# Patch and text embedding, top-k attention, two-stage routed expert products

A Trainium2 kernel in raw Bass, and a series of changes to it. Each change is traced through the code, then its result is given.

The kernel embeds image patches and text into 32 sequences of 68 tokens, runs attention that keeps the largest scores, and then routes 17 tiles of 128 tokens to four of 128 experts in two successive stages. The first expert product runs over 49 groups of four tiles from `slots_x`; the second is split by `PARTS` into two runs of groups that read `slots_g` and write `slots_y`. In both, TensorE turns a tile into `turn_bank`, VectorE copies it to `m_xT`, TensorE multiplies into `bank[2 + t]`, and ScalarE copies the product out and stores it. Indirect DMAs move rows between token order and slot order, and weighted sums on VectorE are interleaved with the turn copies. Counting semaphores such as `m_turn1`, `m_xt1`, `m_mm1`, `m_done1`, `h_in{d}` and `spread{d}` order every buffer's reuse.

## The inputs

The reference program's inputs, by name, type and shape:

~~~text
x: float32 [32, 3, 96, 96]
x_txt: int32 [32, 32]
L0_tok_W: float32 [192, 3840]
L0_tok_b: float32 [192]
L0_tok_gamma: float32 [192]
L0_tok_beta: float32 [192]
L0_txt_weight: float32 [50257, 192]
L0_attn_qkv_w: float32 [576, 192]
L0_attn_qkv_b: float32 [576]
L0_attn_proj_w: float32 [192, 192]
L0_attn_proj_b: float32 [192]
L0_ffn_f_know: float32 [128, 192, 128]
L0_ffn_r_know: float32 [128, 128, 192]
L0_ffn_W_fk: float32 [192, 64]
L0_ffn_b_fk: float32 [64]
L0_ffn_W_rk: float32 [192, 64]
L0_ffn_b_rk: float32 [64]
L0_ffn_emb_fk: float32 [128, 64]
L0_ffn_emb_rk: float32 [128, 64]
~~~

## The kernel

This version passes the check below. Parts that the changes do not touch are left out, as marked.

~~~python
from contextlib import ExitStack
import numpy as np
import concourse.bass as bass
from concourse import mybir
F32 = mybir.dt.float32
BF16 = mybir.dt.bfloat16
I32 = mybir.dt.int32
U32 = mybir.dt.uint32
U16 = mybir.dt.uint16
ALU = mybir.AluOpType
ACT = mybir.ActivationFunctionType
AX = mybir.AxisListType
BATCH, CHANNELS, IMAGE, PATCH = 32, 3, 96, 16
D = 192
HALF = D // 2
HALO = 2 * (IMAGE // PATCH) + 2
GRID = IMAGE // PATCH
NPATCH = GRID * GRID
NTEXT = 32
S = NPATCH + NTEXT
T = BATCH * S
QUADS = BATCH // 4
BLOCK_F = 8 * 8 * CHANNELS
HEADS, HD, TOPK = 12, 16, 32
HH = HEADS // 2
ROWS = HH * S // 4
EPS = 1e-5
SCALE = 0.25
TAKEN = -3.0e38
GAP = 2.0 ** -27
MARK = 3.0e38
NE, R, DS, K4 = 128, 128, 64, 4
P = 128
NT = T // P
SPILL = T * K4 // P
TILES = SPILL + NE
SLOTS = TILES * P
HALVED = P // 2
PARTS = ((0, 7), (7, NT))
SPILLS = (SPILL,) + tuple((end - first) * P * K4 // HALVED for first, end in PARTS)
SPILL_AT = (0, SPILLS[0], SPILLS[0] + SPILLS[1])
PART_ROWS = ((NE + SPILLS[1]) * HALVED, (NE + SPILLS[2]) * HALVED)
PT = HEADS * (HD + 1)
FIRST, LAST = 4, 24
N_ZERO = 28
ZERO_W = TILES * D // N_ZERO
ZERO_G = tuple(-(-n // (P * 7)) * 7 * R // N_ZERO for n in PART_ROWS)
GROUP = 4
GROUPS = TILES // GROUP
MAIN = NE // GROUP
PART_GROUPS = (PART_ROWS[0] // (GROUP * P), PART_ROWS[1] // (GROUP * P))
PART_MAIN = NE * HALVED // (GROUP * P)
FIRST_GROUP = (0, PART_GROUPS[0])
DEPTH = 4
AHEAD = 2
R_CHUNK = 8
def build(nc, a_x, l_x, text_ids, w_shift_a, w_shift_l, w_mid_a, w_mid_l, tok_vec, tok_bias, vocab,
          w_qkv, qk_bias, row_vec, w_proj, f_know, r_know, w_route, route_bias, emb, out):
    ctx = ExitStack()
    with ctx:
        def sb(name, shape, dt=F32):
            return ctx.enter_context(nc.sbuf_tensor(name, shape, dt))
        sem = {}
        def S_(name):
            sem[name] = ctx.enter_context(nc.semaphore(name))
        def dram(name, shape, dt=F32):
            return nc.dram_tensor(name, shape, dt, kind="Internal").ap()
# ... lines 68 to 76 left out
        ones_b = sb("ones_b", [P, P], BF16)
        upper_f = sb("upper_f", [P, P])
        upper_in = sb("upper_in", [P, P])
        eps_col = sb("eps_col", [P, 1])
        minus_half = sb("minus_half", [P, 1])
        minus_one = sb("minus_one", [P, 1])
        gap_col = sb("gap_col", [P, 1])
        half_cols = sb("half_cols", [P, 2])
        iota_e = sb("iota_e", [P, NE])
        iota_t = sb("iota_t", [P, max(SPILLS)])
        head_mask = sb("head_mask", [HALF, HH])
        early = sb("early", [P, 38 * D])
        wa = early[:, 0:16 * D].rearrange("p (s d) -> p s d", d=D)
        wl = early[:, 16 * D:24 * D].rearrange("p (s d) -> p s d", d=D)
        wma = early[:, 24 * D:28 * D].rearrange("p (s d) -> p s d", d=D)
        wml = early[:, 28 * D:30 * D].rearrange("p (s d) -> p s d", d=D)
        text = early[:, 30 * D:38 * D].rearrange("p (s d) -> p s d", d=D)
        m_w = early[:, 0:DEPTH * GROUP * 2 * P].rearrange("p (g t f) -> p g t f", g=DEPTH, t=GROUP)
        m_x = early[:, DEPTH * GROUP * 2 * P:DEPTH * GROUP * (2 * P + D)].rearrange("p (g t f) -> p g t f", g=DEPTH, t=GROUP)
# ... lines 96 to 188 left out
        bank = [ctx.enter_context(nc.psum_tensor(f"bank{i}", [P, 512], F32)) for i in range(8)]
# ... lines 190 to 215 left out
        def own16(b, par):
            return b * 8 + (16 - 8 * par)
# ... lines 218 to 225 left out
        def pair(b, m, ahead):
            return (b - m % 2) // 2 + ahead
        def quad(b, m, ahead):
            return (b - m) // 4 + ahead
        def is_static(b):
            return isinstance(b, int)
        def runs(b, lo, hi):
            return not is_static(b) or lo <= b <= hi
        def route_in_turn(step):
            for i in range(-3, NT):
                step(i)
        def part_of(i):
            return 0 if i < PARTS[0][1] else 1
        def own(i, par, each):
            return i * (each // 2) + (each - each // 2 * par)
# ... lines 241 to 252 left out
        def in_turn(d, n=NT):
            return len(range(d, n, DEPTH))
        def own_d(j, d, each):
            return j * (each // DEPTH) + (each - each // DEPTH * d)
        class Steps:
            def __init__(self, eng, name, per_tile):
                self.eng, self.sem, self.per, self.at, self.base = eng, sem[name], per_tile, per_tile, 0
            def start(self, i):
                assert self.at == self.per, self.at
                self.base, self.at = i * self.per, 0
            def done(self, ins):
                ins.then_inc(self.sem, 1)
                self.at += 1
            def wait(self):
                self.eng.wait_ge(self.sem, self.base + self.at)
        def logits_of(i):
            return bank[(2, 5, 6, 7)[i % 4]][:, 0:2 * NE].rearrange("p (r n) -> p r n", r=2)
        h0_pairs = h0.rearrange("(q s) d -> q s d", s=S)
        @block.sync
        def _(sp):
            sp.dma_start(ids[:], text_ids).then_inc(sem["ids_in"], 16)
            def load_images(p):
                sp.wait_ge(sem["emb_mm"], p)
                sp.dma_start(xa[:], a_x[p] if is_static(p) else a_x[bass.ds(p, 1)].squeeze(0)).then_inc(sem["x_in"], 16)
                sp.dma_start(xl[:], l_x[p] if is_static(p) else l_x[bass.ds(p, 1)].squeeze(0)).then_inc(sem["x_in"], 16)
# ... lines 278 to 282 left out
            def store_patches(p):
                sp.wait_ge(sem["emb_done"], p + 1)
                for j in range(2):
                    row = (2 * p + j) * S
                    sp.dma_start(h0[bass.ds(row, NPATCH), :], tok2[j * NPATCH:(j + 1) * NPATCH, :]).then_inc(sem["emb_out"], 16)
            def load_h0(b, par):
                sp.wait_ge(sem["emb_out"], 32 * (b // 2 + 1) if is_static(b) else (b - par) * 16 + 32)
                if runs(b, 2, BATCH):
                    sp.wait_ge(sem["ln_done"], b - 1)
                sp.dma_start(hb[:, par, :], h0[bass.ds(b * S, S), :]).then_inc(sem[f"hb_in{par}"], 16)
            def load_residual(b, par):
                if runs(b, 2, BATCH):
                    sp.wait_ge(sem["hbp_done"], b - 1)
                sp.dma_start(hbr[:, par, :], h0[bass.ds(b * S, S), :]).then_inc(sem[f"hbr_in{par}"], 16)
# ... lines 297 to 305 left out
            def store_text(g):
                for j in range(4):
                    sp.dma_start(h0_pairs[4 * g + j, NPATCH:S, :], text[32 * j:32 * j + 32, g, :]).then_inc(sem["text_out"], 16)
# ... lines 309 to 319 left out
            def store_h1(b, par):
                sp.wait_ge(sem["h1_done"], b + 1)
                sp.dma_start(h1[bass.ds(b * S, S), :], h1b[:, par, :]).then_inc(sem[f"h1_out{par}"], 16)
            slots_flat = slots_x.rearrange("(p s) d -> p (s d)", p=P)
            slots_g_flat = [rows.rearrange("(p s) d -> p (s d)", p=P) for rows in slots_g]
            def slot(b, m):
# ... lines 326 to 330 left out
                if runs(b, 2, BATCH - 3):
                    sp.dma_start(slots_flat[:, bass.ds((b - 2) * ZERO_W, ZERO_W)], zero[:]).then_inc(sem["slots_zeroed"], 16)
                    for g, width in enumerate(ZERO_G):
                        sp.dma_start(slots_g_flat[g][:, bass.ds((b - 2) * width, width)], zero[:, 0:width]).then_inc(sem["slots_zeroed"], 16)
                if runs(b, 3, BATCH + 1):
                    store_h1(b - 3, 1 - par)
# ... lines 337 to 346 left out
            def load_h1(i):
                if i >= DEPTH:
                    sp.wait_ge(sem["t_norm"], i - DEPTH + 1)
                sp.dma_start(t_h[:, i % DEPTH, :], h1[i * P:(i + 1) * P, :]).then_inc(sem[f"t_in{i % DEPTH}"], 16)
# ... lines 351 to 358 left out
            for i in range(DEPTH, NT):
                load_h1(i)
            def load_spill(matrices, rows, j, d):
                numbers = nc.values_load_multi_w_load_instructions(
                    tile_e[0:1, bass.ds((j - MAIN) * GROUP, GROUP)], engines=[mybir.EngineType.SP], min_val=0, max_val=NE - 1,
                    skip_runtime_bounds_check_because="tile_e is a count of matrices, cut off at NE - 1")[1]
                for t, e in enumerate(numbers):
                    sp.dma_start(m_w[0:rows, d, t:t + 1, 0:matrices.shape[2]],
                                 matrices[:, bass.ds(e, 1), :]).then_inc(sem[f"m_over{d}"], 16)
            def load_first(j, d, spill):
                if not is_static(j) or j >= DEPTH:
                    sp.wait_ge(sem["m_mm0"], (j - DEPTH + 1) * GROUP)
                if spill:
                    load_spill(f_know, HALF, j, d)
# ... lines 373 to 376 left out
            sp.wait_ge(sem["slots_known0"], NT)
            sp.wait_ge(sem["sent0"], 16 * K4 * 9)
            sp.wait_ge(sem["sent1"], 16 * K4 * 8)
            sp.wait_ge(sem["m_mm0"], TILES)
            for e in range(0, NE, R_CHUNK):
                sp.dma_start(r_all[:, e:e + R_CHUNK, :], r_know[:, e:e + R_CHUNK, :]).then_inc(sem["r_in"], 16)
            out_rows = out.rearrange("b s d -> (b s) d")
            def load_res(i):
                if i >= 2:
                    sp.wait_ge(sem["summed2"], i - 1)
                sp.dma_start(t_h[:, i % 2, :], h1[i * P:(i + 1) * P, :]).then_inc(sem[f"res_in{i % 2}"], 16)
            load_res(0)
            load_res(1)
            for i in range(NT):
                sp.wait_ge(sem["summed2"], i + 1)
                sp.dma_start(out_rows[i * P:(i + 1) * P, :], g_sum[:, i % DEPTH, :]).then_inc(sem[f"out_done{i % DEPTH}"], 16)
                if i + 2 < NT:
                    load_res(i + 2)
            for d in range(DEPTH):
                sp.wait_ge(sem[f"out_done{d}"], 16 * in_turn(d))
        @block.gpsimd
        def _(pool):
            nc.gpsimd.memset(ident[:], 0.0)
            nc.gpsimd.memset(minus_half[:], -0.5)
            nc.gpsimd.memset(minus_one[:], -1.0)
            nc.gpsimd.memset(half_cols[:], 0.5)
            nc.gpsimd.memset(gap_col[:], TAKEN * GAP)
            nc.gpsimd.memset(eps_col[:], EPS)
# ... lines 405 to 418 left out
            nc.gpsimd.affine_select(out=upper_in[:], in_=upper_in[:], compare_op=ALU.is_ge, fill=0.0, base=0,
                                    pattern=[[1, P]], channel_multiplier=-1)
            nc.gpsimd.affine_select(out=head_mask[:], in_=head_mask[:], compare_op=ALU.is_ge, fill=0.0, base=0,
                                    pattern=[[-HD, HH]], channel_multiplier=1).then_inc(sem["c_select"], 1)
            pool.wait_ge(sem["c_select"], 1)
            nc.gpsimd.affine_select(out=head_mask[:], in_=head_mask[:], compare_op=ALU.is_ge, fill=0.0, base=HD - 1,
                                    pattern=[[HD, HH]], channel_multiplier=-1)
            nc.gpsimd.iota(iota_e[:], pattern=[[1, NE]], base=0, channel_multiplier=0,
                           allow_small_or_imprecise_dtypes=True)
            nc.gpsimd.iota(iota_t[:], pattern=[[1, max(SPILLS)]], base=0, channel_multiplier=0,
                           allow_small_or_imprecise_dtypes=True).then_inc(sem["consts"], 1)
            pool.wait_ge(sem["ids_in"], 16)
            for g in range(8):
                nc.gpsimd.indirect_dma_start(text[:, g, :], None, vocab,
                                             bass.IndirectOffsetOnAxis(ids[:, g:g + 1], 0)).then_inc(sem["text_in"], 16)
            def residual(b, par):
                pool.wait_ge(sem[f"hbr_in{par}"], own16(b, par))
                if runs(b, 2, BATCH):
                    pool.wait_ge(sem["h1_done"], b - 1)
                nc.gpsimd.tensor_tensor(hbp[:, par, :], hbr[:, par, :], row_b[0:S, 1, :], ALU.add).then_inc(sem["hbp_done"], 1)
            def spread(b, par):
                pool.wait_ge(sem["qk_copied"], b + 1)
                if runs(b, 1, BATCH):
# ... lines 442 to 447 left out
            def embed_rstd(p):
                n = 2 * NPATCH
                pool.wait_ge(sem["emb_aggr"], p + 1)
                nc.gpsimd.tensor_tensor(tmv[:, 2:3], tmv[:, 1:2], eps_col[0:n, :], ALU.add).then_inc(sem["emb_eps"], 1)
                pool.wait_ge(sem["emb_eps"], p + 1)
                nc.gpsimd.tensor_tensor(tmv[:, 3:4], tmv[:, 2:3], minus_half[0:n, :], ALU.pow).then_inc(sem["emb_rstd"], 1)
            def embed_affine(p):
# ... lines 455 to 458 left out
                if runs(p, 1, BATCH):
                    pool.wait_ge(sem["emb_out"], p * 32)
                nc.gpsimd.tensor_tensor(tok2[:], tok[:], tok_row[0:n, 1, :], ALU.add).then_inc(sem["emb_done"], 1)
            def rstd(b):
                n = mv.shape[0]
                pool.wait_ge(sem["ln_aggr"], b + 1)
                nc.gpsimd.tensor_tensor(mv[:, 4:5], mv[:, 0:1], minus_one[0:n, :], ALU.mult)
                nc.gpsimd.tensor_tensor(mv[:, 2:3], mv[:, 1:2], eps_col[0:n, :], ALU.add).then_inc(sem["ln_eps"], 1)
                pool.wait_ge(sem["ln_eps"], b + 1)
                nc.gpsimd.tensor_tensor(mv[:, 3:4], mv[:, 2:3], minus_half[0:n, :], ALU.pow).then_inc(sem["ln_eps2"], 1)
# ... lines 469 to 480 left out
            def slot(b, m):
                par = m % 2
                if runs(b, 1, BATCH):
                    pool.wait_ge(sem["gap_done"], b)
                    if runs(b, 3, BATCH):
                        pool.wait_ge(sem["pt_mm"], 2 * b - 4)
                    nc.gpsimd.tensor_tensor(sc1[:, 1 - par], work[:, 1 - par], tru[:, 1 - par], ALU.add).then_inc(sem["masked"], 1)
                if runs(b, 0, BATCH - 2):
                    spread(b + 1, 1 - par)
# ... lines 490 to 503 left out
            def t_rstd(i):
                mv2 = t_mv[:, i % 2, :]
                pool.wait_ge(sem["t_aggr"], i + 1)
                if i >= 2:
                    pool.wait_ge(sem["t_norm"], i - 1)
                nc.gpsimd.tensor_tensor(mv2[:, 1:2], mv2[:, 1:2], eps_col[:], ALU.add).then_inc(sem["t_eps"], 1)
                pool.wait_ge(sem["t_eps"], i + 1)
                nc.gpsimd.tensor_tensor(mv2[:, 2:3], mv2[:, 1:2], minus_half[:], ALU.pow).then_inc(sem["t_rstd"], 1)
# ... lines 512 to 526 left out
            def t_step(i):
                if i + 3 < NT:
                    t_rstd(i + 3)
                if 0 <= i + 1 < NT:
                    t_one_hot(i + 1)
# ... lines 532 to 547 left out
            def spread_sums(i):
                pool.wait_ge(sem["summed1"], i + 1)
                for k in range(K4):
                    nc.gpsimd.indirect_dma_start(slots_g[part_of(i)], bass.IndirectOffsetOnAxis(s_all[:, 1, i, k:k + 1], 0),
                                                 g_sum[:, i % DEPTH, 0:R], None).then_inc(sem[f"spread{i % DEPTH}"], 16)
            def load_rows(j, d):
                if not is_static(j) or j >= DEPTH:
                    pool.wait_ge(sem["m_turn0"], (j - DEPTH + 1) * GROUP)
                nc.gpsimd.dma_start(m_x[:, d], slots_x[bass.ds(j * (GROUP * P), GROUP * P), :].rearrange(
                    "(p t) d -> p t d", p=P)).then_inc(sem[f"m_in{d}"], 16)
# ... lines 558 to 578 left out
        def _(act):
# ... lines 580 to 593 left out
            def embed_copy(p):
                act.wait_ge(sem["emb_turned"], p + 1)
                act.wait_ge(sem["emb_done"], p)
                nc.scalar.activation(tok[:], ps_vp[0:2 * NPATCH, D:2 * D], ACT.Copy).then_inc(sem["emb_copied"], 1)
# ... lines 598 to 614 left out
            def scale(b, par):
                act.wait_ge(sem["ln_rstd"], b + 1)
                if runs(b, 1, BATCH):
                    act.wait_ge(sem["xt_mm"], b)
                nc.scalar.activation(xn[:], hb[:, par, :], ACT.Identity, bias=mv[:, 5:6], scale=mv[:, 3:4]).then_inc(sem["ln_done"], 1)
# ... lines 620 to 629 left out
            def copy_pt(b, g):
                act.wait_ge(sem["pt_mm"], b * 2 + g + 1)
                if g == 0 and runs(b, 1, BATCH):
                    act.wait_ge(sem["o_mm"], b)
                nc.scalar.activation(pT[:, g, :], ps_pt[0:S, 0:HH * S], ACT.Copy).then_inc(sem["pt_copied"], 1)
# ... lines 635 to 667 left out
            def t_norm(i):
                act.wait_ge(sem[f"t_in{i % DEPTH}"], 16 * (i // DEPTH + 1))
                act.wait_ge(sem["t_shift"], i + 1)
                nc.scalar.activation(xn_all[:, i, :], t_h[:, i % DEPTH, :], ACT.Identity, bias=t_mv[:, i % 2, 3:4],
                                     scale=t_mv[:, i % 2, 2:3]).then_inc(sem["t_norm"], 1)
            def t_turned(i):
                act.wait_ge(sem["t_turn"], i + 1)
                if i >= 1:
                    act.wait_ge(sem["t_qmm"], i)
                nc.scalar.activation(t_xT[:], bank[0][0:HALF, 0:2 * P].rearrange("p (c s) -> p c s", c=2), ACT.Copy).then_inc(sem["t_xt"], 1)
            def t_query(i):
                act.wait_ge(sem["t_qmm"], i + 1)
                if i >= 1:
                    act.wait_ge(sem["t_logit"], i)
                nc.scalar.activation(t_q[:], bank[1][:, 0:P], ACT.Identity, bias=rt_b[:, 0:1]).then_inc(sem["t_qd"], 1)
            def t_exped(i):
                act.wait_ge(sem["t_marked"], i + 1)
# ... lines 685 to 690 left out
            def t_placed(i):
                act.wait_ge(sem["t_pos"], i + 1)
                nc.scalar.activation(place[:, i], bank[3 + i % 2][:, 0:2 * NE].rearrange("p (r n) -> p r n", r=2), ACT.Copy).then_inc(sem["t_placed"], 1)
            def t_step(i):
                if 0 <= i + 2 < NT:
# ... lines 696 to 707 left out
            def keep_first(j, d):
                if not is_static(j) or j >= DEPTH:
                    act.wait_ge(sem[f"m_out{d}"], own_d(j - DEPTH, d, 16))
                for t in range(GROUP):
                    act.wait_ge(sem["m_mm0"], j * GROUP + t + 1)
                    nc.scalar.activation(m_yh[:, d, t, :], bank[2 + t][:, 0:R], ACT.Copy).then_inc(sem["m_done0"], 1)
                act.wait_ge(sem["m_done0"], (j + 1) * GROUP)
                act.dma_start(slots_h[bass.ds(j * (GROUP * P), GROUP * P), :].rearrange("(p t) d -> p t d", p=P),
# ... lines 716 to 723 left out
            for d in range(DEPTH):
                act.wait_ge(sem[f"m_out{d}"], 16 * in_turn(d, GROUPS))
            def load_sums(g, j):
                d = j % DEPTH
                if j >= DEPTH:
                    act.wait_ge(sem["m_turn1"], (j - DEPTH + 1) * GROUP)
                act.dma_start(m_h[:, d], slots_g[g][(j - FIRST_GROUP[g]) * GROUP * P:(j - FIRST_GROUP[g] + 1) * GROUP * P, :].rearrange("(p t) d -> p t d", p=P)).then_inc(sem[f"h_in{d}"], 16)
            def keep_second(g, j):
                d = j % DEPTH
                if j >= DEPTH:
                    act.wait_ge(sem[f"m_out{d}"], 16 * (in_turn(d, GROUPS) + j // DEPTH))
                for t in range(GROUP):
                    act.wait_ge(sem["m_mm1"], j * GROUP + t + 1)
                    nc.scalar.activation(m_y[:, d, t, :], bank[2 + t][:, 0:D], ACT.Copy).then_inc(sem["m_done1"], 1)
                act.wait_ge(sem["m_done1"], (j + 1) * GROUP)
                act.dma_start(slots_y[g][(j - FIRST_GROUP[g]) * GROUP * P:(j - FIRST_GROUP[g] + 1) * GROUP * P, :].rearrange("(p t) d -> p t d", p=P),
                              m_y[:, d]).then_inc(sem[f"m_out{d}"], 16)
            for g, (first, end) in enumerate(PARTS):
                act.wait_ge(sem["summed1"], end)
                for d in range(DEPTH):
                    act.wait_ge(sem[f"spread{d}"], 16 * K4 * in_turn(d, end))
                stop = FIRST_GROUP[g] + PART_GROUPS[g]
                for j in range(FIRST_GROUP[g], FIRST_GROUP[g] + DEPTH):
                    load_sums(g, j)
                for j in range(FIRST_GROUP[g], stop):
                    keep_second(g, j)
                    if j + DEPTH < stop:
                        load_sums(g, j + DEPTH)
        @block.tensor
        def _(pe):
            def embed(p, k):
                if k == 0:
                    pe.wait_ge(sem["x_in"], (p + 1) * 32)
                    pe.wait_ge(sem["emb_bias"], p)
                e = k // 2
                half = ps_eo[0:HALF, e * 4 * NPATCH:(e + 1) * 4 * NPATCH]
                for a in range(2 * (k % 2), 2 * (k % 2) + 2):
                    for c in range(4):
                        nc.tensor.matmul(half, wa[:, 4 * a + c, e * HALF:(e + 1) * HALF],
                                         xa[:, :, a:a + 2 * GRID - 1:2, c:c + 2 * GRID - 1:2],
                                         start=(a == 0 and c == 0), stop=False)
                    for c in range(2):
                        last = nc.tensor.matmul(half, wl[:, 2 * a + c, e * HALF:(e + 1) * HALF],
                                                xl[:, :, a:a + 2 * GRID - 1:2, c:c + GRID],
                                                start=False, stop=(a == 3 and c == 1))
                if k == 3:
                    last.then_inc(sem["emb_mm"], 1)
# ... lines 771 to 859 left out
            pe.wait_ge(sem["emb_scaled"], 1)
            nc.tensor.transpose(bank[5][:, 0:P], emb_s[:].rearrange("p r d -> p (r d)"), ident[:]).then_inc(sem["emb_flip"], 1)
            pe.wait_ge(sem["emb_ready"], 1)
            embed_turn(0, 0, 0)
# ... lines 864 to 904 left out
            def t_query(i):
                pe.wait_ge(sem["t_xt"], i + 1)
                if i >= 1:
                    pe.wait_ge(sem["t_qd"], i)
                for c in range(2):
                    last = nc.tensor.matmul(bank[1][:, 0:P], w_rt[:, c, :], t_xT[:, c, :], start=(c == 0), stop=(c == 1))
                last.then_inc(sem["t_qmm"], 1)
            def t_logits(i):
                pe.wait_ge(sem["t_qd"], i + 1)
                if i >= 4:
                    pe.wait_ge(sem["t_exped"], i - 3)
                    pe.wait_ge(sem["t_marked"], i - 3)
                nc.tensor.matmul(logits_of(i).rearrange("p r n -> p (r n)"), t_q[:], emb_t[:], start=True, stop=True).then_inc(sem["t_logit"], 1)
            def t_position(i):
                at = bank[3 + i % 2][:, 0:2 * NE]
                if i < NT:
                    pe.wait_ge(sem["t_hot"], i + 1)
                if i >= 2:
                    pe.wait_ge(sem["t_placed"], i - 1)
                if i == NT:
                    nc.tensor.matmul(bank[3 + NT % 2][:, 2 * NE:3 * NE], ones_b[:], seen_before[:], start=True, stop=True)
                if i >= 1:
                    pe.wait_ge(sem["t_seen"], i)
                    last = nc.tensor.matmul(at, ones_b[:], t_seen[:, i % 2].rearrange("p r n -> p (r n)"), start=True, stop=(i == NT))
                if i < NT:
                    last = nc.tensor.matmul(at, upper_b[:], t_hot[:, i % 3].rearrange("p r n -> p (r n)"), start=(i == 0), stop=True)
                last.then_inc(sem["t_pos"], 1)
            def t_step(i):
                if 0 <= i + 2 < NT:
                    t_turn(i + 2)
                if 0 <= i + 1 < NT:
                    t_logits(i + 1)
                if i >= 0:
                    t_position(i)
                if 0 <= i + 2 < NT:
                    t_query(i + 2)
            route_in_turn(t_step)
            t_position(NT)
            pe.wait_ge(sem["base_steps"], 1)
            pe.wait_ge(sem["t_exped"], NT)
            pe.wait_ge(sem["t_placed"], NT)
            for q, part in enumerate((0, 2, 1)):
                last = nc.tensor.transpose(bank[0][:, q * P:(q + 1) * P], count[:, part, :], ident[:])
            last.then_inc(sem["base_products"], 1)
            pe.wait_ge(sem["base_steps"], 7)
            for q in range(3):
                last = nc.tensor.matmul(bank[1][:, q * NE:(q + 1) * NE], ntile_b[:, q, :], upper_f[:], start=True, stop=True)
            last.then_inc(sem["base_products"], 1)
            nc.tensor.matmul(bank[6][:, 0:3], upper_in[:], ntile[:], start=True, stop=True).then_inc(sem["base_products"], 1)
            pe.wait_ge(sem["base_steps"], 13)
            nc.tensor.matmul(bank[3][:, 0:sum(SPILLS)], ones_f[:], ended[:], start=True, stop=True).then_inc(sem["base_products"], 1)
            def turn_first(j, d, t, spill):
                if t == 0:
                    pe.wait_ge(sem[f"m_in{d}"], own_d(j, d, 16))
                    if spill:
                        pe.wait_ge(sem[f"m_over{d}"], own_d(j - MAIN, d, 16 * GROUP))
                    else:
                        pe.wait_ge(sem[f"m_w{d}"], own_d(j, d, 16))
                if not is_static(j) or j >= 1:
                    pe.wait_ge(sem["m_xt0"], (j - 1) * GROUP + t + 1)
                for c in range(2):
                    last = nc.tensor.transpose(turn_bank[t][0:HALF, c * P:(c + 1) * P], m_x[:, d, t, c:D:2], ident[:])
                last.then_inc(sem["m_turn0"], 1)
            def multiply_first(j, d, t):
                pe.wait_ge(sem["m_xt0"], j * GROUP + t + 1)
                if not is_static(j) or j >= 1:
                    pe.wait_ge(sem["m_done0"], (j - 1) * GROUP + t + 1)
                for c in range(2):
                    last = nc.tensor.matmul(bank[2 + t][:, 0:R], m_xT[0:HALF, t, c * P:(c + 1) * P],
                                            m_w[0:HALF, d, t, c * R:(c + 1) * R], start=(c == 0), stop=(c == 1))
                last.then_inc(sem["m_mm0"], 1)
            def first_product(j, d, spill):
                for t in range(GROUP):
                    if t + AHEAD < GROUP:
                        turn_first(j, d, t + AHEAD, spill)
                    elif not (is_static(j) and j == GROUPS - 1):
                        turn_first(j + 1, (d + 1) % DEPTH, t + AHEAD - GROUP, spill or (is_static(j) and j == MAIN - 1))
                    multiply_first(j, d, t)
            pe.wait_ge(sem["tiles_known"], 1)
            for t in range(AHEAD):
                turn_first(0, 0, t, False)
            groups_of(pe, first_product)
            def turn_second(j, t):
                d = j % DEPTH
                if t == 0:
                    pe.wait_ge(sem[f"h_in{d}"], 16 * (j // DEPTH + 1))
                if j >= 1:
                    pe.wait_ge(sem["m_xt1"], (j - 1) * GROUP + t + 1)
                nc.tensor.transpose(turn_bank[t][:, 0:P], m_h[:, d, t, :], ident[:]).then_inc(sem["m_turn1"], 1)
            def multiply_second(j, t, matrices, spill):
                pe.wait_ge(sem["m_xt1"], j * GROUP + t + 1)
                if j >= 1:
                    pe.wait_ge(sem["m_done1"], (j - 1) * GROUP + t + 1)
                for h, matrix in enumerate(matrices):
                    if spill:
                        last = nc.tensor.matmul(bank[2 + t][:, 0:D], m_xT[:, t, h * P:(h + 1) * P], matrix, start=(h == 0), stop=(h == 1))
                    else:
                        last = nc.tensor.matmul(bank[2 + t][h * HALVED:(h + 1) * HALVED, 0:D], m_halves[:, t, h, :], matrix, start=True, stop=True)
                last.then_inc(sem["m_mm1"], 1)
            def second_product(g, j, matrices, spill):
                stop = FIRST_GROUP[g] + PART_GROUPS[g]
                for t in range(0, GROUP, AHEAD):
                    for ahead in range(t + AHEAD, t + 2 * AHEAD):
                        if ahead < GROUP:
                            turn_second(j, ahead)
                        elif j + 1 < stop:
                            turn_second(j + 1, ahead - GROUP)
                    for now in range(t, t + AHEAD):
                        multiply_second(j, now, matrices[2 * now:2 * now + 2], spill)
            pe.wait_ge(sem["r_in"], 16 * (NE // R_CHUNK))
            for g in range(2):
                for t in range(AHEAD):
                    turn_second(FIRST_GROUP[g], t)
                for jj in range(PART_GROUPS[g]):
                    if jj < PART_MAIN:
                        matrices = [r_all[:, jj * 2 * GROUP + e, :] for e in range(2 * GROUP)]
                    else:
                        at = SPILL_AT[1 + g] + (jj - PART_MAIN) * 2 * GROUP
                        numbers = nc.values_load_multi_w_load_instructions(
                            tile_e[0:1, at:at + 2 * GROUP], engines=[mybir.EngineType.PE], min_val=0, max_val=NE - 1,
                            skip_runtime_bounds_check_because="tile_e is a count of matrices, cut off at NE - 1")[1]
                        matrices = [r_all[:, bass.ds(e, 1), :].squeeze(1) for e in numbers]
                    second_product(g, FIRST_GROUP[g] + jj, matrices, jj >= PART_MAIN)
        @block.vector
        def _(dve):
            def plain():
                dve.sem_inc(sem["dve_steps"], 1)
            def embed_norm(p):
                dve.wait_ge(sem["emb_copied"], p + 1)
                nc.vector.bn_stats(tstat[:, 0:6], tok[:]).then_inc(sem["emb_stat"], 1)
                dve.wait_ge(sem["emb_stat"], p + 1)
                plain()
                nc.vector.bn_aggr(tmv[:, 0:2], tstat[:, 0:6]).then_inc(sem["emb_aggr"], 1)
            def embed_scale(p):
                dve.wait_ge(sem["emb_rstd"], p + 1)
                nc.vector.tensor_scalar(tok[:], tok[:], tmv[:, 0:1], tmv[:, 3:4], ALU.subtract, ALU.mult).then_inc(sem["emb_norm"], 1)
# ... lines 1041 to 1056 left out
            def add_bias_v(b, par):
# ... lines 1058 to 1061 left out
                nc.vector.tensor_tensor(v[:, par, :, 0:HD], ps_vp[0:S, 0:D].rearrange("p (h c) -> p h c", h=HEADS),
                                        row_b[0:S, 0, :].rearrange("p (h c) -> p h c", h=HEADS), ALU.add).then_inc(sem["v_done"], 1)
            def take8(b, par, r):
                base = 16 * b + 4 * r
                for half in range(2):
                    if r > 0 or runs(b, 1, BATCH):
                        dve.wait_ge(sem["topk"], base - 1 + half)
                        plain()
                    for c in range(4 * half, 4 * half + 4):
                        last = nc.vector.max(top8[:, c, :], work[:, par, c, :])
                    last.then_inc(sem["topk"], 1)
                for half in range(2):
                    dve.wait_ge(sem["topk"], base + 1 + half)
                    plain()
                    for c in range(4 * half, 4 * half + 4):
                        last = nc.vector.match_replace(work[:, par, c, :], top8[:, c, :], work[:, par, c, :], TAKEN)
                    last.then_inc(sem["topk"], 1)
            def finish(b, par):
                dve.wait_ge(sem["proj_mm"], b + 1)
                dve.wait_ge(sem["hbp_done"], b + 1)
                if runs(b, 2, BATCH):
                    dve.wait_ge(sem[f"h1_out{par}"], own16(b - 2, par))
                nc.vector.tensor_tensor(h1b[:, par, :], ps_vp[0:S, D:2 * D], hbp[:, par, :], ALU.add).then_inc(sem["h1_done"], 1)
            nc.vector.memset(zero[:], 0.0).then_inc(sem["zeroed"], 1)
            nc.vector.memset(v[:], 1.0).then_inc(sem["zeroed"], 1)
# ... lines 1087 to 1094 left out
            nc.vector.memset(emb_t[:], 0.0).then_inc(sem["fresh"], 1)
            nc.vector.memset(count[:], 0.0).then_inc(sem["fresh"], 1)
            nc.vector.tensor_tensor(emb_s[:], emb_n[:], emb_n[:], ALU.mult).then_inc(sem["emb_steps"], 1)
            dve.wait_ge(sem["emb_steps"], 1)
            nc.vector.tensor_reduce(emb_m[:, 0:2], emb_s[:], AX.X, ALU.add).then_inc(sem["emb_ss"], 1)
            dve.wait_ge(sem["emb_root"], 1)
            nc.vector.tensor_scalar(emb_m[:, 4:6], emb_m[:, 2:4], 1e-8, None, ALU.add).then_inc(sem["emb_steps"], 1)
            dve.wait_ge(sem["emb_steps"], 2)
            nc.vector.reciprocal(emb_m[:, 6:8], emb_m[:, 4:6]).then_inc(sem["emb_steps"], 1)
# ... lines 1104 to 1109 left out
            nc.vector.tensor_copy(emb_t[0:DS, 0:NE], bank[5][0:DS, 0:P])
            nc.vector.tensor_copy(emb_t[DS:P, NE:2 * NE], bank[5][DS:P, 0:P]).then_inc(sem["emb_ready"], 1)
            embed_norm(0)
            embed_scale(0)
# ... lines 1114 to 1163 left out
            def t_stats(i):
                dve.wait_ge(sem[f"t_in{i % DEPTH}"], 16 * (i // DEPTH + 1))
                if i >= 2:
                    dve.wait_ge(sem["t_aggr"], i - 1)
                nc.vector.bn_stats(t_stat[:, i % 2, 0:6], t_h[:, i % DEPTH, :]).then_inc(sem["t_stat"], 1)
# ... lines 1169 to 1178 left out
            def t_indices(i):
                dve.wait_ge(sem["t_peak"], i + 1)
                nc.vector.tensor_scalar(t_nm[:, i, :], top[:, i, :, 0], -1.0, None, ALU.mult)
                if i >= 2:
                    dve.wait_ge(sem["t_marked"], i - 1)
                nc.vector.tensor_copy(t_four[:, i % 2, :, 0:K4], top[:, i, :, 0:K4]).then_inc(sem["t_index"], 1)
                for r in range(2):
                    nc.vector.max_index(idx[:, i, r, :], top[:, i, r, :], logits_of(i)[:, r, :])
# ... lines 1187 to 1208 left out
            nc.vector.tensor_copy(idf[:], idx[:, :, :, 0:K4])
            nc.vector.tensor_tensor(e_all[:], top[:, :, :, 0:K4], top[:, :, :, 0:1].to_broadcast([P, NT, 2, K4]), ALU.subtract).then_inc(sem["t_weights"], 1)
            dve.wait_ge(sem["base_products"], 1)
            totals = bank[0][:, 0:3 * P:P]
# ... lines 1213 to 1237 left out
            def find_slots(r, i):
                st = slot_steps[r]
                q, size = (1 + part_of(i), HALVED) if r else (0, P)
                st.start(i)
                st.done(nc.vector.scalar_tensor_tensor(s_over[:], place[:, i, r], float(size), base[:, q], ALU.is_ge, ALU.mult))
                st.wait()
                st.done(nc.vector.tensor_tensor(s_at[:], s_over[:], place[:, i, r], ALU.add))
                st.wait()
                for k in range(K4):
                    last = nc.vector.scalar_tensor_tensor(s_hit[:, k, :], iota_e[:], idf[:, i, r, k:k + 1], s_at[:],
                                                          ALU.is_equal, ALU.mult, accum_out=s_f[:, k:k + 1])
                st.done(last)
                st.wait()
                st.done(nc.vector.scalar_tensor_tensor(s_i[:, 0], idf[:, i, r], float(size), s_f[:], ALU.mult, ALU.add))
                st.wait()
                nc.vector.tensor_scalar(s_i[:, 1], s_i[:, 0], P - 1, 2, ALU.bitwise_and, ALU.logical_shift_left)
                nc.vector.tensor_scalar(s_i[:, 2], s_i[:, 0], 7, GROUP - 1, ALU.logical_shift_right, ALU.bitwise_and)
                st.done(nc.vector.tensor_scalar(s_i[:, 3], s_i[:, 0], 9, 9, ALU.logical_shift_right, ALU.logical_shift_left))
                st.wait()
                st.done(nc.vector.tensor_tensor(s_i[:, 1], s_i[:, 1], s_i[:, 2], ALU.add))
                st.wait()
                nc.vector.tensor_tensor(s_all[:, r, i, :], s_i[:, 1], s_i[:, 3], ALU.add).then_inc(sem[f"slots_known{r}"], 1)
                dve.wait_ge(sem[f"slots_known{r}"], i + 1)
            for i in range(NT):
                find_slots(0, i)
            dve.wait_ge(sem["t_weights"], 2)
            nc.vector.tensor_reduce(e_sum[:], e_all[:], AX.X, ALU.add).then_inc(sem["t_weights"], 1)
            dve.wait_ge(sem["t_exped"], NT)
            dve.wait_ge(sem["t_weights"], 3)
            nc.vector.scalar_tensor_tensor(z_all[:], z_all[:], 1e-8, e_sum[:], ALU.mult, ALU.add).then_inc(sem["t_weights"], 1)
            dve.wait_ge(sem["t_weights"], 4)
            nc.vector.reciprocal(e_sum[:], z_all[:]).then_inc(sem["t_weights"], 1)
            dve.wait_ge(sem["t_weights"], 5)
            nc.vector.tensor_tensor(weights[:], e_all[:], e_sum[:].unsqueeze(3).to_broadcast([P, NT, 2, K4]), ALU.mult).then_inc(sem["t_weights"], 1)
            dve.wait_ge(sem["t_weights"], 6)
            def turned_first(j):
                for t in range(GROUP):
                    dve.wait_ge(sem["m_turn0"], j * GROUP + t + 1)
                    if not is_static(j) or j >= 1:
                        dve.wait_ge(sem["m_mm0"], (j - 1) * GROUP + t + 1)
                    nc.vector.tensor_copy(m_xT[0:HALF, t, :], turn_bank[t][0:HALF, 0:2 * P]).then_inc(sem["m_xt0"], 1)
            turned_first(0)
            with dve.Fori(1, GROUPS - DEPTH + 1, DEPTH) as j:
                for d in range(DEPTH):
                    turned_first(j + d)
            dve.wait_ge(sem["m_mm0"], GROUPS * GROUP)
            nc.vector.memset(m_xT[:], 0.0).then_inc(sem["halves_cleared"], 1)
            dve.wait_ge(sem["halves_cleared"], 1)
            def turned_second(j):
                for t in range(GROUP):
                    dve.wait_ge(sem["m_turn1"], j * GROUP + t + 1)
                    if j >= 1:
                        dve.wait_ge(sem["m_mm1"], (j - 1) * GROUP + t + 1)
                    nc.vector.tensor_copy(m_halves[:, t], turn_bank[t][:, 0:P].rearrange("p (h s) -> p h s", h=2)).then_inc(sem["m_xt1"], 1)
            sums = [None, Steps(dve, "sum_steps1", K4 - 1), Steps(dve, "sum_steps2", K4)]
            def sum_back(r, i, width):
                st = sums[r]
                d = i % DEPTH
                st.start(i)
                dve.wait_ge(sem[f"got{d}"], 16 * K4 * (i // DEPTH + 1 + (in_turn(d) if r == 2 else 0)))
                if i >= DEPTH:
                    dve.wait_ge(sem[f"spread{d}"], 16 * K4 * (i // DEPTH)) if r == 1 else dve.wait_ge(sem[f"out_done{d}"], 16 * (i // DEPTH))
                elif r == 2:
                    dve.wait_ge(sem[f"spread{d}"], 16 * K4 * in_turn(d))
                for k in range(K4):
                    w = weights[:, i, r - 1, k:k + 1]
                    if k == 0:
                        st.done(nc.vector.tensor_scalar(g_sum[:, d, 0:width], g_in[:, d, 0, 0:width], w, None, ALU.mult))
                        continue
                    st.wait()
                    ins = nc.vector.scalar_tensor_tensor(g_sum[:, d, 0:width], g_in[:, d, k, 0:width], w,
                                                         g_sum[:, d, 0:width], ALU.mult, ALU.add)
                    if r == 1 and k == K4 - 1:
                        ins.then_inc(sem["summed1"], 1)
                    else:
                        st.done(ins)
                if r == 2:
                    st.wait()
                    dve.wait_ge(sem[f"res_in{i % 2}"], 16 * (i // 2 + 1))
                    nc.vector.tensor_tensor(g_sum[:, d, :], g_sum[:, d, :], t_h[:, i % 2, :], ALU.add).then_inc(sem["summed2"], 1)
            def first_sums(i):
                find_slots(1, i)
                sum_back(1, i, R)
            def beside(g, tiles, step):
                done = 0
                for n in range(PART_GROUPS[g]):
                    turned_second(FIRST_GROUP[g] + n)
                    while done < len(tiles) and (done + 1) * PART_GROUPS[g] <= (n + 1) * len(tiles):
                        step(tiles[done])
                        done += 1
                assert done == len(tiles)
            def output(i):
                sum_back(2, i, D)
            for i in range(*PARTS[0]):
                first_sums(i)
            beside(0, range(*PARTS[1]), first_sums)
# ... lines 1334 to 1336 left out
_INS = ["a_x", "l_x", "text_ids", "w_shift_a", "w_shift_l", "w_mid_a", "w_mid_l", "tok_vec", "tok_bias", "vocab",
# ... lines 1338 to 1369 left out
def kernel(**inputs):
# ... lines 1371 to 1376 left out
    for name in _INS:
        a = np.ascontiguousarray(laid[name])
        arrays[f"in_{name}"] = a
        args.append(nc.dram_tensor(f"in_{name}", a.shape, _mybir.dt.from_np(a.dtype), kind="ExternalInput").ap())
    args.append(nc.dram_tensor("out", (BATCH, S, D), F32, kind="ExternalOutput").ap())
# ... lines 1382 to 1385 left out
~~~

## The check

Each version is built for the chip and then run in the instruction-level simulator with its race detector on. The run must end, and the outputs must be finite and agree with the reference within bounds. A version can fail by a data race (a PSUM bank conflict among them), a semaphore race, a deadlock, NaN or inf, wrong values, a read of memory that it has not written, or a refusal by the build. The simulator fills memory that was never written with NaN and refuses most reads of bytes that still belong to an earlier tile.

## Change 1, to the kernel above

~~~diff
--- before.py
+++ after.py
@@ -36,8 +36,8 @@
 TILES = SPILL + NE
 SLOTS = TILES * P
 HALVED = P // 2
-PARTS = ((0, 7), (7, NT))
-SPILLS = (SPILL,) + tuple((end - first) * P * K4 // HALVED for first, end in PARTS)
+PARTS = ((0, 9), (9, NT))
+SPILLS = (SPILL, 9 * P * K4 // HALVED, 8 * P * K4 // HALVED)
 SPILL_AT = (0, SPILLS[0], SPILLS[0] + SPILLS[1])
 PART_ROWS = ((NE + SPILLS[1]) * HALVED, (NE + SPILLS[2]) * HALVED)
 PT = HEADS * (HD + 1)
~~~

The change moves the boundary between the two parts of the routed tiles in `PARTS` from tile 7 to tile 9 and writes the two later entries of `SPILLS` as constants for 9 and 8 tiles. Two things are to be checked: whether `PART_ROWS`, `PART_GROUPS` and `SPILL_AT` still describe whole groups holding every spill tile, and whether the `spread{d}` waits counted by `in_turn(d, end)` cover each part's scatters.

`SPILLS` is (68, 72, 64): nine tiles route 9 * 128 * 4 = 4608 rows and eight route 4096, each divided by 64. An expert with n rows in a part has its main tile and then at most n / 64 more, so 72 and 64 tiles hold every overflow. `PART_ROWS` becomes (12800, 12288), exactly 25 and 24 times 512, so `PART_GROUPS` is (25, 24) and still sums to 49. `SPILL_AT` is (0, 68, 140): from `jj` 16 on, part 0 reads nine times eight numbers at 68 to 139 and part 1 eight times eight at 140 to 203, inside `sum(SPILLS)` = 204.

Each `spread_sums(i)` adds 4 * 16 to `spread{i % DEPTH}`. For `end` 9 the waits are 192 on semaphore 0 (tiles 0, 4, 8) and 128 on the others; for 17 they are 320 and 256. Tile 12 cannot fill semaphore 0 early, nor tiles 9 to 11 the others, because `sum_back` waits for 192 or 128 there before raising the `summed1` that the scatter needs. Every scatter of a part has landed before its rows are loaded.

Verdict: it passes the check.

Result: the version passed the check.

## Change 2, to the kernel above

~~~diff
--- before.py
+++ after.py
@@ -939,12 +939,13 @@
                 if 0 <= i + 2 < NT:
                     t_query(i + 2)
             route_in_turn(t_step)
+            nc.tensor.matmul(bank[3 + NT % 2][:, 2 * NE:3 * NE], ones_b[:], seen_before[:], start=True, stop=True)
             t_position(NT)
             pe.wait_ge(sem["base_steps"], 1)
             pe.wait_ge(sem["t_exped"], NT)
             pe.wait_ge(sem["t_placed"], NT)
-            for q, part in enumerate((0, 2, 1)):
-                last = nc.tensor.transpose(bank[0][:, q * P:(q + 1) * P], count[:, part, :], ident[:])
+            for q in range(3):
+                last = nc.tensor.transpose(bank[0][:, q * P:(q + 1) * P], count[:, q, :], ident[:])
             last.then_inc(sem["base_products"], 1)
             pe.wait_ge(sem["base_steps"], 7)
             for q in range(3):
@@ -987,7 +988,7 @@
             def turn_second(j, t):
                 d = j % DEPTH
                 if t == 0:
-                    pe.wait_ge(sem[f"h_in{d}"], 16 * (j // DEPTH + 1))
+                    pe.wait_ge(sem[f"m_in{d}"], 16 * (in_turn(d, GROUPS) + j // DEPTH + 1))
                 if j >= 1:
                     pe.wait_ge(sem["m_xt1"], (j - 1) * GROUP + t + 1)
                 nc.tensor.transpose(turn_bank[t][:, 0:P], m_h[:, d, t, :], ident[:]).then_inc(sem["m_turn1"], 1)
~~~

The change issues the `seen_before` matmul once more ahead of `t_position(NT)`, transposes the parts of `count` in index order, and makes `turn_second` wait on `m_in{d}` instead of `h_in{d}`. Two things are to be checked: whether each block of `bank[0]` holds the part of `count` that its readers take it for, and whether the load of `m_h` raises `m_in{d}` to the awaited value.

Blocks 1 and 2 of `bank[0]` took `count[:, 2]` and `count[:, 1]`; now they take 1 and 2. `totals = bank[0][:, 0:3 * P:P]` keeps block order and `find_slots` picks `base[:, q]` by part, so the two parts are exchanged. `load_sums` fills `m_h` and raises `h_in{d}`, while `turn_second` asks `m_in{d}` for more than the `in_turn(d, GROUPS)` loads of `load_rows`. Both are faults, but both stand behind the added matmul in TensorE's program.

That matmul writes columns 256 to 383 of `bank[3 + NT % 2]`, which is bank 4 for 17 tiles. ScalarE's `t_placed(15)` reads columns 0 to 255 of the same bank once `t_pos` is 16. The last `t_placed` wait ahead of the matmul is in `t_position(16)`, for 15, which covers tiles 0 to 14. The wait for 16 is inside `t_position(17)`, after it.

So TensorE can write bank 4 while ScalarE reads it. Disjoint columns do not help: the Trainium skill's page "PSUM — Partial Sum Buffer" says that two engines on one bank and quadrant collide, reads included, and that the read can return wrong data.

Verdict: it fails with a data race.

Result: the version failed with a data race.

~~~text
PsumBankConflict: PSUM bank conflict (core 0): PE WRITE(bank4) and the earlier Activation READ(bank4) both use PSUM bank 4, partitions 0-31, and nothing orders them: the earlier instruction is Activation instruction #609 and engine PE is only synchronized with Activation instructions through #606. Two engines may not access one 2048-byte PSUM bank within the same 32-partition quadrant at the same time, reads included and whether or not their bytes overlap (here partitions 0-127 on Activation and 0-127 on PE): the bank is one single-ported RAM per partition and the hardware does not arbitrate. On trn2 the NEFF runs to completion and NRT reports TRAINIUM_NC_ERROR_TYPE_PSUM_COLLISION (NRT_EXEC_COMPLETED_WITH_ERR, code 1004), a colliding read can return corrupted data and a colliding Activation or DVE write is mostly dropped; measured for every pairing of a PE write, an Activation read or write and a DVE read or write in one block, clean across quadrants and across banks. Order the two with a semaphore wait, or put them on different banks. (neuron-cc's scheduler fences such pairs, in a pass concourse does not run; Tile serializes the accesses to each PSUM bank.)
[cut]
~~~

## Change 3, to the kernel above

~~~diff
--- before.py
+++ after.py
@@ -1256,7 +1256,8 @@
                 st.wait()
                 st.done(nc.vector.tensor_tensor(s_i[:, 1], s_i[:, 1], s_i[:, 2], ALU.add))
                 st.wait()
-                nc.vector.tensor_tensor(s_all[:, r, i, :], s_i[:, 1], s_i[:, 3], ALU.add).then_inc(sem[f"slots_known{r}"], 1)
+                first_row = float(sum(PART_ROWS[:part_of(i)])) if r else 0.0
+                nc.vector.scalar_tensor_tensor(s_all[:, r, i, :], s_i[:, 1], first_row, s_i[:, 3], ALU.add, ALU.add).then_inc(sem[f"slots_known{r}"], 1)
                 dve.wait_ge(sem[f"slots_known{r}"], i + 1)
             for i in range(NT):
                 find_slots(0, i)
@@ -1270,25 +1271,16 @@
             dve.wait_ge(sem["t_weights"], 5)
             nc.vector.tensor_tensor(weights[:], e_all[:], e_sum[:].unsqueeze(3).to_broadcast([P, NT, 2, K4]), ALU.mult).then_inc(sem["t_weights"], 1)
             dve.wait_ge(sem["t_weights"], 6)
-            def turned_first(j):
+            def turned(r, j, rows, width):
                 for t in range(GROUP):
-                    dve.wait_ge(sem["m_turn0"], j * GROUP + t + 1)
+                    dve.wait_ge(sem[f"m_turn{r}"], j * GROUP + t + 1)
                     if not is_static(j) or j >= 1:
-                        dve.wait_ge(sem["m_mm0"], (j - 1) * GROUP + t + 1)
-                    nc.vector.tensor_copy(m_xT[0:HALF, t, :], turn_bank[t][0:HALF, 0:2 * P]).then_inc(sem["m_xt0"], 1)
-            turned_first(0)
+                        dve.wait_ge(sem[f"m_mm{r}"], (j - 1) * GROUP + t + 1)
+                    nc.vector.tensor_copy(m_xT[0:rows, t, 0:width], turn_bank[t][0:rows, 0:width]).then_inc(sem[f"m_xt{r}"], 1)
+            turned(0, 0, HALF, 2 * P)
             with dve.Fori(1, GROUPS - DEPTH + 1, DEPTH) as j:
                 for d in range(DEPTH):
-                    turned_first(j + d)
-            dve.wait_ge(sem["m_mm0"], GROUPS * GROUP)
-            nc.vector.memset(m_xT[:], 0.0).then_inc(sem["halves_cleared"], 1)
-            dve.wait_ge(sem["halves_cleared"], 1)
-            def turned_second(j):
-                for t in range(GROUP):
-                    dve.wait_ge(sem["m_turn1"], j * GROUP + t + 1)
-                    if j >= 1:
-                        dve.wait_ge(sem["m_mm1"], (j - 1) * GROUP + t + 1)
-                    nc.vector.tensor_copy(m_halves[:, t], turn_bank[t][:, 0:P].rearrange("p (h s) -> p h s", h=2)).then_inc(sem["m_xt1"], 1)
+                    turned(0, j + d, HALF, 2 * P)
             sums = [None, Steps(dve, "sum_steps1", K4 - 1), Steps(dve, "sum_steps2", K4)]
             def sum_back(r, i, width):
                 st = sums[r]
@@ -1321,7 +1313,7 @@
             def beside(g, tiles, step):
                 done = 0
                 for n in range(PART_GROUPS[g]):
-                    turned_second(FIRST_GROUP[g] + n)
+                    turned(1, FIRST_GROUP[g] + n, P, P)
                     while done < len(tiles) and (done + 1) * PART_GROUPS[g] <= (n + 1) * len(tiles):
                         step(tiles[done])
                         done += 1
~~~

The change adds a first-row offset for the part to `s_all`, merges both turn copies into `turned`, which writes `m_xT` densely, and drops the clearing of `m_xT`. Two things are to be checked: whether the offset rows lie inside the `slots_g[part_of(i)]` that `spread_sums` indexes, and whether `multiply_second` reads through `m_halves` and `m_xT` only columns holding the current tile's data or zeros.

For part 1, `first_row` is `PART_ROWS[0]` = 11776, and `spread_sums` indexes the separate buffer `slots_g[part_of(i)]`, whose 26 groups make 13312 rows. Experts from 24 on start at row 24 * 64 = 1536, so their rows reach 13312 and lie past the last group. This fault comes later: in `beside`, tile 7's step follows the copies of group 2, and the copy of group 1 already waits for `m_mm1` >= 1, the first product of group 0.

That product reads `m_halves[:, t, h, :]` on all 128 partitions. Half 1 lies in columns 128 to 255 of `m_xT`, since the spill branch takes `m_xT[:, t, h * P:(h + 1) * P]` as its operand. `turned(0, ...)` writes that block only on `HALF` = 96 partitions. `turned(1, ..., P, P)` writes 128 partitions but only columns 0 to 127, and the `memset` of `m_xT` that covered the rest is gone.

In group 0, tile 0, the matmul with h = 1 therefore meets 32 partitions that were never written, while partitions 0 to 95 hold first-product leftovers. The current tile's second half sits unread in columns 64 to 127, so a chip would compute wrong rows too.

Verdict: it reads memory that it has not written, or goes out of bounds.

Result: the version read memory that it had not written, or went out of bounds.

~~~text
RuntimeError: Attempt to read data for sbuf tensor m_xT (id: 103) accessed memory that's partially uninitialized
~~~
